# A change to a kernel

A Trainium2 kernel in raw Bass. Each change is traced through the code before it is run; then its result is given, and at the end why.

## The inputs

From the reference program:

~~~python
kernel_name = 'mk_gnn_preln_d1_gnn_r8_da53ee'
_drawn_inputs = setup_inputs
def setup_inputs(seed: int=0):
    np.random.seed(seed)
    _w = jnp.asarray
    def _rec_inputs():
        import jax
        import jax.numpy as jnp
        _gk = jax.random.key(seed)
        x = -0.000202 + 1 * jax.random.normal(jax.random.fold_in(_gk, 1), (6250, 128), jnp.float32)
        src = jax.random.randint(jax.random.fold_in(_gk, 2), (200000,), 0, 6250, jnp.int32)
        dst = jnp.minimum((6250 * jax.random.uniform(jax.random.fold_in(_gk, 3), (200000,)) ** 2.0).astype(jnp.int32), 49999)
        _o = jnp.argsort(dst, stable=True)
        src = src[_o]
        dst = dst[_o]
        return (x, src, dst)
    x, src, dst = _rec_inputs()
    def _L0_gnn_setup():
        import jax, jax.numpy as jnp
        import numpy as np
        N_NODES = 6250
        N_EDGES = 50000
        IN_DIM = 128
        HIDDEN = 128
        OUT_DIM = 128
        MIX = 4
        def _gelu(x):
            return jax.nn.gelu(x, approximate=False)
        key = jax.random.key(seed)
        ks = jax.random.split(key, 8)
        X = jax.random.normal(ks[0], (N_NODES, IN_DIM), dtype=jnp.float32)
        edge_index = jax.random.randint(ks[1], (2, N_EDGES), 0, N_NODES, dtype=jnp.int64)
        s = lambda fan_in: 1.0 / np.sqrt(fan_in)
        W1 = jax.random.uniform(ks[2], (HIDDEN, IN_DIM), jnp.float32, -s(IN_DIM), s(IN_DIM))
        b1 = jax.random.uniform(ks[3], (HIDDEN,), jnp.float32, -s(IN_DIM), s(IN_DIM))
        WA = jax.random.uniform(ks[4], (HIDDEN, HIDDEN), jnp.float32, -s(HIDDEN), s(HIDDEN))
        WB = jax.random.uniform(ks[5], (MIX, HIDDEN), jnp.float32, -s(HIDDEN), s(HIDDEN))
        W2 = jax.random.uniform(ks[6], (OUT_DIM, 2 * HIDDEN), jnp.float32, -s(2 * HIDDEN), s(2 * HIDDEN))
        b2 = jax.random.uniform(ks[7], (OUT_DIM,), jnp.float32, -s(2 * HIDDEN), s(2 * HIDDEN))
        return {'X': X, 'edge_index': edge_index, 'W1': W1, 'b1': b1, 'WA': WA, 'WB': WB, 'W2': W2, 'b2': b2}
    _L0_gnn_all = _L0_gnn_setup()
    _L0_gnn_in = {k: v for k, v in _L0_gnn_all.items() if k in ('W1', 'b1', 'WA', 'WB', 'W2', 'b2')}
    del _L0_gnn_all
    return {'x': x, 'src': src, 'dst': dst, 'L0_gnn_W1': _L0_gnn_in['W1'], 'L0_gnn_b1': _L0_gnn_in['b1'], 'L0_gnn_WA': _L0_gnn_in['WA'], 'L0_gnn_WB': _L0_gnn_in['WB'], 'L0_gnn_W2': _L0_gnn_in['W2'], 'L0_gnn_b2': _L0_gnn_in['b2']}
def setup_inputs(seed=0):
    import zlib
    import numpy as np
    out = dict(_drawn_inputs(seed))
    spreads = {}
    factors = {'L0_gnn_b1': 6.811, 'L0_gnn_WA': 8.0, 'L0_gnn_WB': 8.0}
    for name, (base, spread) in spreads.items():
        noise = np.random.default_rng([zlib.crc32(name.encode()), seed]).standard_normal(out[name].shape)
        drawn = base * np.exp(spread * noise) if base else spread * noise
        out[name] = jnp.asarray(drawn.astype(out[name].dtype))
    for name, factor in factors.items():
        out[name] = (out[name] * factor).astype(out[name].dtype)
    return out
~~~

## The kernel

This version passes the check below. Parts that the changes do not touch are left out, as marked.

~~~python
import concourse.bass as bass
from concourse import mybir
from contextlib import ExitStack
from functools import partial
P = 128
N = 6250
E = 200000
D = 128
MIX = 4
NT = -(-N // P)
NCH = -(-NT // 4)
EARLY = 10
AHEAD = 6
G = 2
GPS = 7
U = GPS * G
STEPS = -(-E // (P * U))
ET = STEPS * U
NG = ET // G
GP = 112
GC = NG // GP
W = 24
PASSES = -(-N // W)
NACC = N + W
MS = 3
ROW = D + MIX
RS = ROW + 1
PAD_DST = 1 << 20
CG = 4
CT = NT * CG * G
CN = 416
CW = 8
AW = CN + CW
PL = MIX + 1
SPL = 3
WROWS = MIX * SPL
EXACT = 256
AB = 7
NAB = NT // AB
S1 = NT
S2 = PL * NAB
assert CT + (S1 + S2) * U == ET and NAB * AB == NT and AB <= GPS
EPS = 1e-5
RSQRT_BITS = 0x5F3759DF
assert NG == GP * GC and NACC >= NT * P
def gnn_kernel(nc, x, src_e, dst_e, dst_g, w1t, b1, wat, wbt, w2t, b2, out):
    f32 = mybir.dt.float32
    i32 = mybir.dt.int32
    i16 = mybir.dt.int16
    bf16 = mybir.dt.bfloat16
    f16 = mybir.dt.float16
    ALU = mybir.AluOpType
    ACT = mybir.ActivationFunctionType
    AX = mybir.AxisListType
    ctx = ExitStack()
    with ctx:
        def sb(name, shape, dt=f32):
            return ctx.enter_context(nc.sbuf_tensor(name, shape, dt))
        def sem(name):
            return ctx.enter_context(nc.semaphore(name))
        table = nc.dram_tensor("node_table", [NT * P, ROW], f32, kind="Internal").ap()
        parts = nc.dram_tensor("product_parts", [PL, NT, P, SPL * P], bf16, kind="Internal").ap()
        own = nc.dram_tensor("own_part", [P, NT, D], f32, kind="Internal").ap()
        most_d = nc.dram_tensor("largest_counts", [P], f32, kind="Internal").ap()
        sums_d = nc.dram_tensor("mix_sums", [MIX + 1, NT * P], f32, kind="Internal").ap()
        weights_d = nc.dram_tensor("mix_weights", [WROWS, NT * P], bf16, kind="Internal").ap()
        bounds = nc.dram_tensor("window_bounds", [2, NG], i32, kind="Internal").ap()
        counts = sb("counts", [P, NT, AW], bf16)
        x_sb = counts[:, :, :].rearrange("p a n -> p (a n)").bitcast(f32)[:, 0:NT * D]\
            .rearrange("p (a d) -> p a d", d=D)
        words = counts[:, :, :].rearrange("p a n -> p (a n)").bitcast(f32)
        def behind_x(at, size):
            return words[:, NT * D + at:NT * D + at + size]
        ident = behind_x(0, P)
        w1_sb = behind_x(P, D)
# ... lines 76 to 80 left out
        weights = behind_x(0, NT * P // 2).bitcast(bf16)[0:WROWS, :]
        sums_n = behind_x(NT * P // 2, PL * NT).rearrange("p (m a) -> p m a", m=PL)
        acc = sb("acc", [P, PL, NACC])
        accs = acc[0:PL, MIX, :]
        edges = sb("edges", [P, 2, ET], i32)
        src_i, dst_i = edges[:, 0, :], edges[:, 1, :]
        dloc = dst_i.bitcast(f32)
        gmin = sb("gmin", [GP, GC], i32)
        gmax = sb("gmax", [GP, GC], i32)
        gspan = sb("gspan", [GP, GC], i32)
        key_a = sb("key_a", [P, CT])
        key_b = sb("key_b", [P, CT])
        zero = sb("zero", [P, P], bf16)
        iota_a = sb("iota_a", [P, NT * CW], f16)
        iota_b = sb("iota_b", [P, P], bf16)
        hot_a = sb("hot_a", [P, 2, G, NT * CW], bf16)
        choose = hot_a[0:WROWS, :, :, :].rearrange("p b t n -> p (b t n)")[:, 0:MIX * P]\
            .rearrange("p (m n) -> p m n", m=MIX)
        hot_b = sb("hot_b", [P, 2, G, P], bf16)
        most = sb("most", [P, NAB])
        most_p = sb("most_p", [P, 1])
        marks = sb("marks", [1, 4])
        flag = sb("flag", [1, 1], i32)
        span = sb("span", [1, 1], i32)
        idx = sb("idx", [P, U], i32)
        ring = sb("ring", [P, U, RS])
        mask = sb("mask", [P, MS, G, MIX + 1, W])
        iota = sb("iota", [P, MIX + 1, W])
        wb_sb = sb("wb_sb", [P, MIX])
        w2a_sb = sb("w2a_sb", [P, D])
        b1_sb = sb("b1_sb", [P, 1])
        done = sb("done", [P, 1])
        row = sb("row", [P, 2, 4, ROW])
        work = acc[:, MIX - 1, 0:12 * 4 * P].rearrange("p (k n) -> p k n", k=12)
        z = [work[:, i, :].rearrange("p (a d) -> p a d", d=D) for i in (0, 1)]
        hn = [work[:, i, :] for i in (2, 3)]
        ht = [work[:, i, :] for i in (4, 5, 6)]
        gu = [work[:, i, :] for i in (7, 8)]
        gh = [work[:, i, :] for i in (9, 10)]
        stats = work[:, 11, 0:6 * NT].rearrange("p (a s) -> p a s", s=6)
        newton = work[:, 11, 6 * NT:7 * NT]
        room = sb("room", [P, MIX * 4 * P])
        dstg = room[0:GP, 0:GC * G * P].bitcast(i32).rearrange("p (c e) -> p c e", c=GC)
        base_b = room[:, 0:NG].bitcast(i32)
        spans = room[0:1, NG:2 * NG].bitcast(i32)
        tops = room[0:1, 2 * NG:2 * NG + S1 * CG]
        cf = room[:, 0:PL * P].rearrange("p (m d) -> p m d", m=PL)
        rest = room[:, PL * P:2 * PL * P].rearrange("p (m d) -> p m d", m=PL)
        crow = room[:, 2 * PL * P:2 * PL * P + ROW]
        most_r = room[0:1, 2 * PL * P + ROW:2 * PL * P + ROW + P]
        c3 = row[:, :, :, :].rearrange("p b a d -> p (b a d)").bitcast(bf16)[:, 0:PL * SPL * P]\
            .rearrange("p (m s d) -> p m s d", m=PL, s=SPL)
        after_most = 2 * PL * P + ROW + P
        base = room[0:1, after_most:after_most + NG // 2].bitcast(i16)
        base_c = room[0:1, after_most + NG // 2:after_most + (NG + S1 * CG) // 2].bitcast(i16)
        cbuf = room[:, :].bitcast(bf16)[:, 0:AB * SPL * P].rearrange("p (a s d) -> p a s d", a=AB, s=SPL)
        res = room[:, 0:8 * D].rearrange("p (b a d) -> p b a d", b=2, a=4)
        weights_n = room[:, 8 * D:8 * D + MIX * NT].rearrange("p (m a) -> p m a", m=MIX)
        left_n = room[:, 10 * D:10 * D + MIX * NT].rearrange("p (m a) -> p m a", m=MIX)
        parts_n = room[:, 12 * D:12 * D + WROWS * NT // 2].bitcast(bf16)\
            .rearrange("p (m s a) -> p m s a", m=MIX, s=SPL)
        unit = room[:, 15 * D:16 * D]
        fa = [row[:, i, :, :].rearrange("p a d -> p (a d)") for i in (0, 1)]
        ps = ctx.enter_context(nc.psum_tensor("ps", [P, 8, 512], f32))
        XQ = [0, 4, 12, 20, 28, 36, 44, NT]
        XP = len(XQ) - 1
        ld_x = [sem(f"ld_x{i}") for i in range(XP)]
        ld_w = sem("ld_w")
        ld_b2 = sem("ld_b2")
        ld_src = sem("ld_src")
# ... lines 151 to 178 left out
        own_loaded = [sem(f"own_loaded{i}") for i in range(4)]
        marks_ready = sem("marks_ready")
        plane_set = sem("plane_set")
        hots_ready = sem("hots_ready")
# ... lines 183 to 198 left out
        most_loaded = sem("most_loaded")
        moved = sem("moved")
        cleared = sem("cleared")
        flag_ready = sem("flag_ready")
# ... lines 203 to 221 left out
        def tiles(c):
            return range(4 * c, min(4 * c + 4, NT))
        def cols(c):
            return slice(512 * c, 512 * c + P * len(tiles(c)))
        def x_part(c):
            return next(q for q in range(XP) if 4 * c < XQ[q + 1])
        def gather_step(pool, n):
            for j in range(GPS):
                pool.wait_ge(idx_ready, GPS * n + j + 1)
                pool.nop(nofuse=True)
                for s in range(G * j, G * j + G):
                    pool.indirect_dma_start(
                        out=ring[:, s, 0:ROW], out_offset=None, in_=table,
                        in_offset=bass.IndirectOffsetOnAxis(ap=idx[:, s:s + 1], axis=0),
                    ).then_inc(gathered[s], 16)
        def index_copy(act, tile, n, j):
            act.wait_ge(group_summed, GPS * n + j + 1)
            nc.scalar.activation(idx[:, G * j:G * j + G], src_i[:, bass.ds(tile + G * j, G)],
                                 ACT.Copy).then_inc(idx_ready, 1)
        def h_rows(act, c):
            k = len(tiles(c))
            act.wait_ge(rows_ready, c + 1)
            if c >= 2:
                act.wait_ge(row_stored[c % 2], 16 * (c // 2))
            nc.scalar.activation(row[:, c % 2, 0:k, 0:D],
                                 ps[:, 4 + c % 2, 0:P * k].rearrange("p (a d) -> p a d", d=D),
                                 ACT.Copy).then_inc(h_copied, 1)
        def node_gelu(act, c):
            k = P * len(tiles(c))
            act.wait_ge(node_ready, c + 1)
            if c >= 2:
                act.wait_ge(out_ready, c - 1)
            nc.scalar.activation(fa[c % 2][:, 0:k], acc[:, 0, cols(c)], ACT.Gelu).then_inc(fa_ready, 1)
        def results(act, c):
            k = len(tiles(c))
            act.wait_ge(out_ready, c + 1)
            if c >= 2:
                act.wait_ge(res_stored[c % 2], 16 * (c // 2))
            nc.scalar.activation(res[:, c % 2, 0:k, :], ps[:, 6 + c % 2, 0:P * k].rearrange("p (a d) -> p a d", d=D),
                                 ACT.Copy).then_inc(res_ready, 1)
        def table_rows(v, c):
            k = len(tiles(c))
            v.wait_ge(rows_ready, c + 1)
            if c >= 2:
                v.wait_ge(row_stored[c % 2], 16 * (c // 2))
            nc.vector.tensor_copy(row[:, c % 2, 0:k, D:ROW],
                                  ps[:, 6, 0:MIX * k].rearrange("p (a m) -> p a m", m=MIX))\
                .then_inc(t_copied, 1)
            v.wait_ge(own_ready, c + 1)
            v.wait_ge(b2_added, c + 1)
            nc.vector.tensor_tensor(x_sb[:, 4 * c:4 * c + k, :], x_sb[:, 4 * c:4 * c + k, :],
                                    ps[:, 7, 0:P * k].rearrange("p (a d) -> p a d", d=D),
                                    ALU.add).then_inc(own_added, 1)
        def window_starts(v, regs, row, first, largest):
            v.load(regs, row[:, bass.ds(first, len(regs))])
            return [v.snap(reg, min_val=0, max_val=largest) for reg in regs]
        start_regs = [nc.vector.alloc_register(f"start_{j}") for j in range(GPS)]
        start_regs_c = [nc.vector.alloc_register(f"start_in_a_{g}") for g in range(CG)]
        def scatter_step(v, tile, group, n, between):
            def masks(j):
                for t in range(G):
                    s = G * j + t
                    v.wait_ge(gathered[s], 16 * n + 16)
                    last = nc.vector.scalar_tensor_tensor(
                        mask[:, j % MS, t, :, :], iota[:, :, :], dloc[:, bass.ds(tile + s, 1)],
                        ring[:, s, D:D + MIX + 1][:, :, None].to_broadcast([P, MIX + 1, W]),
                        ALU.is_equal, ALU.mult)
                last.then_inc(masks_ready, 1)
            starts = window_starts(v, start_regs, base, group, N)
            def add(j):
                v.wait_ge(group_summed, GPS * n + GPS + j + 1)
                v.wait_ge(added, GPS * n + j + 1)
                at = acc[:, :, bass.ds(starts[j], W)]
                nc.vector.tensor_tensor(at, at, ps[:, j % MS, 0:PL * W].rearrange("p (m w) -> p m w", w=W),
                                        ALU.add).then_inc(added, 1)
            for j in range(GPS):
                masks(j)
                if j >= MS - 1:
                    add(j - MS + 1)
                if j in between:
                    between[j]()
            for j in range(GPS - MS + 1, GPS):
                add(j)
        def hots(v, i, g):
            for t in range(G):
                at = bass.ds(G * (CG * i + g) + t, 1)
                nc.vector.tensor_scalar(hot_b[:, g % 2, t, :], iota_b[:, :], key_b[:, at], None, ALU.is_equal)
                last = nc.vector.tensor_scalar(hot_a[:, g % 2, t, :], iota_a[:, :], key_a[:, at], None, ALU.is_equal)
            last.then_inc(hots_ready, 1)
        def add_counts(v, i, g, starts):
            v.wait_ge(counted, CG * i + g + 1)
            v.wait_ge(counts_added, CG * i + g + 1)
            at = counts[:, :, bass.ds(starts[g], CW)]
            nc.vector.tensor_tensor(at, at, ps[:, 3 + g % 2, 0:NT * CW].rearrange("p (a w) -> p a w", w=CW),
                                    ALU.add).then_inc(counts_added, 1)
        def project(pe, c):
            pe.wait_ge(own_loaded[c // 4], 16)
            if c >= 2:
                pe.wait_ge(res_ready, c - 1)
            k = len(tiles(c))
            nc.tensor.matmul(ps[:, 6 + c % 2, 0:P * k], unit, x_sb[:, 4 * c:4 * c + k, :].rearrange("p a d -> p (a d)"),
                             start=True, stop=False)
            pe.wait_ge(fa_ready, c + 1)
            for j in range(k):
                o = ps[:, 6 + c % 2, P * j:P * j + P]
                last = nc.tensor.matmul(o, fa[c % 2][:, P * j:P * j + P], w2a_sb[:, :], start=False, stop=(j == k - 1))
            last.then_inc(out_ready, 1)
        def spread_weights(pe, c, h):
            t = 2 * c + h
            if t >= 3:
                pe.wait_ge(prod_ready, t - 2)
            for b in range(2):
                last = nc.tensor.matmul(ps[:, 2 * (t % 3) + b, 0:P * len(tiles(c))], choose[:, 2 * h + b, :],
                                        weights[:, P * 4 * c:P * 4 * c + P * len(tiles(c))], start=True, stop=True)
            last.then_inc(spread, 1)
        def node_rows(pe, c):
            if c >= 2:
                pe.wait_ge(h_copied, c - 1)
            pe.wait_ge(gu_ready, c + 1)
            for j in range(len(tiles(c))):
                nc.tensor.transpose(ps[:, 4 + c % 2, P * j:P * j + P], ht[c % 3][:, P * j:P * j + P], ident)
            if c > 0:
                pe.wait_ge(t_copied, c)
            for j in range(len(tiles(c))):
                m = MIX * j
                last = nc.tensor.matmul(ps[:, 6, m:m + MIX], gu[c % 2][:, P * j:P * j + P],
# ... lines 348 to 351 left out
            pe.wait_ge(gh_ready, c + 1)
            for j in range(len(tiles(c))):
                last = nc.tensor.matmul(ps[:, 7, P * j:P * j + P], gh[c % 2][:, P * j:P * j + P], w2b_sb,
                                        start=True, stop=True)
            last.then_inc(own_ready, 1)
        def sum_step(pe, n, between):
            for j in range(GPS):
                pe.wait_ge(masks_ready, GPS * n + j + 1)
                o = ps[:, j % MS, :]
                for t in range(G):
# ... lines 362 to 369 left out
        def count(pe, i, g):
            pe.wait_ge(hots_ready, CG * i + g + 1)
            for t in range(G):
                last = nc.tensor.matmul(ps[:, 3 + g % 2, 0:NT * CW], hot_b[:, g % 2, t, :], hot_a[:, g % 2, t, :],
                                        start=(t == 0), stop=(t == G - 1))
            last.then_inc(counted, 1)
        def general_path(eng, step):
            eng.wait_ge(flag_ready, 1)
            flagged = eng.value_load(flag[0:1, 0:1], min_val=0, max_val=1)
            with eng.If(flagged >= 1):
                widest = eng.value_load(span[0:1, 0:1], min_val=0, max_val=N)
                with eng.Fori(0, PASSES) as q:
                    with eng.If(widest >= q * W):
                        with eng.Fori(0, STEPS) as i:
                            step(eng, i, S1 + S2 + q * STEPS + i)
        def table_stored(eng):
            eng.wait_ge(row_stored[0], 16 * ((NCH + 1) // 2))
            eng.wait_ge(row_stored[1], 16 * (NCH // 2))
        def load_parts(sp_, m0, m1):
            with sp_.Fori(m0, m1) as m:
                with sp_.Fori(0, NAB) as ab:
                    sp_.wait_ge(multiplied, NAB * m + ab + 1)
                    sp_.dma_start(cbuf.rearrange("p a s d -> p a (s d)"),
                                  parts[bass.ds(m, 1), bass.ds(AB * ab, AB), :, :]
                                  .rearrange("m a p x -> p (m a) x")).then_inc(cbuf_loaded, 16)
        def store(sp_, c):
            k = len(tiles(c))
            sp_.wait_ge(res_ready, c + 1)
            sp_.dma_start(out[:, 4 * c:4 * c + k, :], res[:, c % 2, 0:k, :]).then_inc(res_stored[c % 2], 16)
        @block.sync
        def _(sp_):
# ... lines 401 to 406 left out
            sp_.dma_start(b1_sb[:, :], b1).then_inc(ld_w, 16)
            sp_.dma_start(b2_sb, b2.to_broadcast([P, D])).then_inc(ld_b2, 16)
            sp_.dma_start(dstg, dst_g).then_inc(ld_dstg, 16)
            for q in range(2, XP):
# ... lines 411 to 416 left out
            sp_.wait_ge(st_bounds, 32)
            sp_.dma_start(base_b, bounds[0:1, :].to_broadcast([P, NG])).then_inc(ld_base, 16)
            sp_.dma_start(spans, bounds[1:2, :]).then_inc(ld_base, 16)
            for c in range(NCH):
                k = len(tiles(c))
                sp_.wait_ge(h_copied, c + 1)
                sp_.wait_ge(t_copied, c + 1)
                sp_.dma_start(table[cols(c), :].rearrange("(a p) d -> p a d", p=P),
                              row[:, c % 2, 0:k, :]).then_inc(row_stored[c % 2], 16)
                sp_.wait_ge(own_added, c + 1)
                sp_.dma_start(own[:, 4 * c:4 * c + k, :], x_sb[:, 4 * c:4 * c + k, :])\
                    .then_inc(own_stored[c >= EARLY], 16)
            sp_.sem_inc(parts_free, 1)
            table_stored(sp_)
            sp_.wait_ge(marks_ready, 1)
            sp_.dma_start(crow, table[0:P, :]).then_inc(crow_loaded, 16)
            with sp_.Fori(1, NT) as i:
                sp_.wait_ge(products_made, i)
                sp_.dma_start(crow, table[bass.ds(P * i, P), :]).then_inc(crow_loaded, 16)
                sp_.wait_ge(part_lo, i)
                sp_.dma_start(parts[:, bass.ds(i - 1, 1), :, :].rearrange("m a p x -> p (m a) x"),
                              c3.rearrange("p m s d -> p m (s d)")).then_inc(parts_stored, 16)
                sp_.wait_ge(parts_stored, 16 * i)
# ... lines 440 to 448 left out
            sp_.dma_start(most_r, most_d.rearrange("(a p) -> a p", a=1)).then_inc(most_loaded, 16)
            load_parts(sp_, 1, PL)
            sp_.wait_ge(edges_done, 1)
            sp_.wait_ge(multiplied, S2 + 1)
            sp_.dma_start(sums_d, accs[:, 0:NT * P]).then_inc(sums_stored, 16)
            sp_.wait_ge(sums_stored, 16)
            sp_.dma_start(sums_n, sums_d.rearrange("r (p a) -> p r a", a=NT)).then_inc(sums_loaded, 16)
            sp_.wait_ge(weights_ready, 1)
            sp_.dma_start(weights_d.rearrange("r (p a) -> p r a", a=NT),
                          parts_n.rearrange("p m s a -> p (m s) a")).then_inc(weights_stored, 16)
            sp_.wait_ge(weights_stored, 16)
            sp_.dma_start(weights, weights_d).then_inc(weights_loaded, 16)
            for q in range(4):
                a = slice(16 * q, min(16 * q + 16, NT))
                sp_.dma_start(x_sb[:, a, :], own[:, a, :]).then_inc(own_loaded[q], 16)
            for c in range(NCH):
                store(sp_, c)
            sp_.wait_ge(res_stored[0], 16 * ((NCH + 1) // 2))
            sp_.wait_ge(res_stored[1], 16 * (NCH // 2))
        @block.gpsimd
        def _(pool):
            pool.memset(ident, 0.0).then_inc(consts, 1)
            pool.iota(iota[:, :, :], [[0, MIX + 1], [1, W]], base=0, channel_multiplier=0,
                      allow_small_or_imprecise_dtypes=True).then_inc(consts, 1)
            pool.iota(iota_a[:, :], [[1, NT * CW]], base=0, channel_multiplier=0,
                      allow_small_or_imprecise_dtypes=True).then_inc(consts, 1)
            pool.iota(iota_b[:, :], [[1, P]], base=0, channel_multiplier=0,
                      allow_small_or_imprecise_dtypes=True).then_inc(consts, 1)
            pool.wait_ge(consts, 4)
            pool.affine_select(out=ident, in_=ident, compare_op=ALU.not_equal, fill=1.0,
                               base=0, pattern=[[-1, P]], channel_multiplier=1).then_inc(consts, 1)
            pool.memset(ring[:, :, ROW:RS], 1.0).then_inc(consts, 1)
            pool.memset(zero[:, :], 0.0).then_inc(consts, 1)
            clear = [acc[:, m, NACC * q // 3:NACC * (q + 1) // 3] for m in (*range(MIX - 1), MIX) for q in range(3)]
            assert len(clear) == NCH - 1
            for c in range(NCH):
                if c == 0:
                    pool.wait_ge(ld_b2, 16)
                else:
                    pool.memset(clear[c - 1], 0.0).then_inc(zeroed, 1)
                k = len(tiles(c))
                pool.wait_ge(z_ready, c + 1)
                pool.tensor_tensor(x_sb[:, 4 * c:4 * c + k, :], x_sb[:, 4 * c:4 * c + k, :],
                                   b2_sb[:, None, :].to_broadcast([P, k, D]), ALU.add).then_inc(b2_added, 1)
            pool.wait_ge(own_stored[0], 16 * EARLY)
            pool.memset(words[:, 0:4 * EARLY * D], 0.0).then_inc(zeroed, 1)
            pool.sem_inc(group_summed, GPS)
            for first in (added, counts_added, rest_made, multiplied, product_added):
                pool.sem_inc(first, 1)
            table_stored(pool)
            with pool.Fori(0, S1 + S2) as i:
                gather_step(pool, i)
            general_path(pool, lambda eng, i, n: gather_step(eng, n))
            pool.wait_ge(edges_done, 1)
            pool.memset(unit, 0.0).then_inc(chosen, 1)
            pool.memset(choose[:, :, :], 1.0).then_inc(chosen, 1)
            pool.wait_ge(chosen, 2)
            pool.affine_select(out=unit, in_=unit, compare_op=ALU.not_equal, fill=1.0,
                               base=0, pattern=[[-1, P]], channel_multiplier=1).then_inc(chosen, 1)
            pool.affine_select(out=choose[:, :, :], in_=choose[:, :, :], compare_op=ALU.is_ge, fill=0.0,
                               base=0, pattern=[[-SPL, MIX], [0, P]], channel_multiplier=1).then_inc(chosen, 1)
            pool.wait_ge(chosen, 4)
            pool.affine_select(out=choose[:, :, :], in_=choose[:, :, :], compare_op=ALU.is_ge, fill=0.0,
                               base=SPL - 1, pattern=[[SPL, MIX], [0, P]], channel_multiplier=-1).then_inc(chosen, 1)
            for c in range(NCH):
                pool.wait_ge(prod_ready, 2 * c + 2)
                pool.tensor_tensor(acc[:, 0:2, cols(c)], acc[:, 0:2, cols(c)], acc[:, 2:4, cols(c)],
                                   ALU.add).then_inc(pair_ready, 1)
        @block.scalar
        def _(act):
            def normalise(c):
                act.wait_ge(stats_ready, x_part(c) + 1)
                if c >= 2:
                    act.wait_ge(zt_ready, c - 1)
                for j, a in enumerate(tiles(c)):
                    last = nc.scalar.activation(z[c % 2][:, j, :], x_sb[:, a, :], ACT.Identity,
                                                scale=rstd[:, a:a + 1], bias=mv[:, a, 0:1])
                last.then_inc(z_ready, 1)
            normalise(0)
            act.wait_ge(ld_w, 96)
            for c in range(NCH + 3):
                if c + 1 < NCH:
                    normalise(c + 1)
                if c < NCH:
                    k = P * len(tiles(c))
                    act.wait_ge(zt_ready, c + 1)
                    if c >= 2:
# ... lines 536 to 555 left out
            act.wait_ge(ld_src, 16)
            act.wait_ge(marks_ready, 1)
            nc.scalar.activation(cf[:, MIX, :], iota_b[:, :], ACT.Copy, scale=0.0).then_inc(plane_set, 1)
            act.wait_ge(plane_set, 1)
            nc.scalar.activation(cf[:, MIX, MIX:PL], ring[:, 0, ROW:RS], ACT.Copy).then_inc(plane_set, 1)
            act.wait_ge(plane_set, 2)
            def split_step(i):
# ... lines 563 to 579 left out
            with act.Fori(1, S1) as i:
                split_step(i)
            split_step(S1)
            with act.Fori(1, S2) as i:
                for j in range(GPS):
                    index_copy(act, CT + U * S1 + U * i, S1 + i, j)
            def index_step(eng, i, n):
                for j in range(GPS):
                    index_copy(eng, U * i, n, j)
            general_path(act, index_step)
# ... lines 590 to 598 left out
        def _(v):
            link_count = [0]
            def link(ins):
                ins.then_inc(dve, 1)
                link_count[0] += 1
            def chained():
                v.wait_ge(dve, link_count[0])
            def statistics(a0, a1, part):
                v.wait_ge(ld_x[part], 16)
                for a in range(a0, a1):
                    link(nc.vector.bn_stats(stats[:, a, :], x_sb[:, a, :]))
                chained()
                for a in range(a0, a1):
                    link(nc.vector.bn_aggr(mv[:, a, :], stats[:, a, :]))
                chained()
                var, r = mv[:, a0:a1, 1], rstd[:, a0:a1]
                link(nc.vector.tensor_scalar_add(var, var, EPS))
                chained()
                link(nc.vector.tensor_scalar(r.bitcast(i32), var.bitcast(i32), 1, None, ALU.logical_shift_right))
                chained()
                link(nc.vector.tensor_scalar(r.bitcast(i32), r.bitcast(i32), -1.0, float(RSQRT_BITS),
                                             ALU.mult, ALU.add))
                for _ in range(3):
                    chained()
                    link(nc.vector.tensor_tensor(newton[:, a0:a1], r, r, ALU.mult))
                    chained()
                    link(nc.vector.scalar_tensor_tensor(newton[:, a0:a1], newton[:, a0:a1], -0.5, var,
                                                        ALU.mult, ALU.mult))
                    chained()
                    link(nc.vector.scalar_tensor_tensor(r, newton[:, a0:a1], 1.5, r, ALU.add, ALU.mult))
                chained()
                mean = mv[:, a0:a1, 0]
                nc.vector.scalar_tensor_tensor(mean, mean, -1.0, r, ALU.mult, ALU.mult).then_inc(stats_ready, 1)
            for q in (0, 1):
                statistics(XQ[q], XQ[q + 1], q)
            for c in range(NCH + 3):
                if c % 2 == 0 and c // 2 + 2 < XP:
                    q = c // 2 + 2
                    statistics(XQ[q], XQ[q + 1], q)
                if c == 1:
                    v.wait_ge(ld_dstg, 16)
                    nc.vector.tensor_reduce(gmin[:, :], dstg, axis=AX.X, op=ALU.min)
                    link(nc.vector.tensor_reduce(gmax[:, :], dstg, axis=AX.X, op=ALU.max))
                    chained()
                    nc.vector.tensor_tensor(gspan[:, :], gmax[:, :], gmin[:, :], ALU.subtract)\
                        .then_inc(bounds_ready, 1)
                if c >= 3:
                    table_rows(v, c - 3)
            v.wait_ge(ld_base, 32)
            v.wait_ge(ld_dst, 16)
            v.wait_ge(ld_src, 16)
            link(nc.vector.tensor_tensor(dloc.rearrange("p (g t) -> p g t", t=G),
                                         dst_i.rearrange("p (g t) -> p g t", t=G),
                                         base_b[:, :, None].to_broadcast([P, NG, G]), ALU.subtract))
            link(nc.vector.tensor_reduce(span[:, :], spans, axis=AX.X, op=ALU.max))
            link(nc.vector.tensor_reduce(marks[:, 0:1], spans, axis=AX.X, op=ALU.max))
            link(nc.vector.tensor_reduce(marks[:, 1:2], spans[:, 0:S1 * CG], axis=AX.X, op=ALU.max))
            link(nc.vector.tensor_tensor(tops, base_b[0:1, 0:S1 * CG], spans[:, 0:S1 * CG], ALU.add))
            link(nc.vector.tensor_scalar(key_a[:, :].bitcast(i32), src_i[:, 0:CT], P.bit_length() - 1, None,
                                         ALU.logical_shift_right))
            chained()
            link(nc.vector.tensor_reduce(marks[:, 2:3], tops, axis=AX.X, op=ALU.max))
            chained()
            link(nc.vector.tensor_copy(base, base_b[0:1, :]))
            nc.vector.tensor_scalar_min(base_c, base_b[0:1, 0:S1 * CG], float(CN)).then_inc(marks_ready, 1)
            link(nc.vector.scalar_tensor_tensor(key_b[:, :], key_a[:, :].bitcast(i32), -float(P), src_i[:, 0:CT],
                                                ALU.mult, ALU.add))
            link(nc.vector.scalar_tensor_tensor(key_a[:, :], key_a[:, :].bitcast(i32), float(CW), dloc[:, 0:CT],
                                                ALU.mult, ALU.add))
            link(nc.vector.memset(acc[:, MIX - 1, :], 0.0))
            v.wait_ge(own_stored[1], 16 * (NCH - EARLY))
            link(nc.vector.memset(words[:, 4 * EARLY * D:], 0.0))
            v.wait_ge(zeroed, NCH)
            v.wait_ge(marks_ready, 1)
            chained()
            with v.Fori(0, S1) as i:
                starts = window_starts(v, start_regs_c, base_c, CG * i, CN)
                def leave_rest():
                    v.wait_ge(part_hi, i + 1)
                    nc.vector.tensor_tensor(rest, cf, c3[:, :, 0, :], ALU.subtract).then_inc(rest_made, 1)
                def last_part():
                    v.wait_ge(part_mid, i + 1)
                    v.wait_ge(rest_made, i + 2)
                    nc.vector.tensor_tensor(c3[:, :, 2, :], rest, c3[:, :, 1, :], ALU.subtract).then_inc(part_lo, 1)
                scatter_step(v, CT + U * i, S1 * CG + GPS * i, i, {
                    0: lambda: hots(v, i, 0),
                    1: lambda: hots(v, i, 1),
                    2: lambda: (add_counts(v, i, 0, starts), hots(v, i, 2)),
                    4: lambda: (leave_rest(), add_counts(v, i, 1, starts), hots(v, i, 3)),
                    5: lambda: add_counts(v, i, 2, starts),
                    6: lambda: add_counts(v, i, 3, starts),
                })
                last_part()
            def product_steps(m0, m1):
                with v.Fori(m0, m1) as m:
                    with v.Fori(0, NAB) as ab:
                        u = NAB * m + ab
                        n = S1 + u
                        if m1 == 1:
                            nc.vector.tensor_reduce(most[:, bass.ds(ab, 1)], counts[:, bass.ds(AB * ab, AB), 0:CN],
                                                    axis=AX.XY, op=ALU.max).then_inc(most_made, 1)
                        scatter_step(v, CT + U * n, S1 * CG + GPS * n, n, {})
                        v.wait_ge(multiplied, u + 2)
                        v.wait_ge(added, GPS * (n + 1) + 1)
                        at = acc[:, bass.ds(m, 1), 0:CN].rearrange("p m n -> p (m n)")
                        nc.vector.tensor_tensor(at, at, ps[:, 5, 0:CN], ALU.add).then_inc(product_added, 1)
                        v.wait_ge(product_added, u + 2)
                        v.nop(nofuse=True)
            v.wait_ge(counts_added, S1 * CG + 1)
            product_steps(0, 1)
            v.wait_ge(most_made, NAB)
            nc.vector.tensor_reduce(most_p[:, :], most[:, :], axis=AX.X, op=ALU.max).then_inc(most_ready, 1)
            product_steps(1, PL)
            v.wait_ge(most_loaded, 16)
            link(nc.vector.tensor_reduce(marks[:, 3:4], most_r, axis=AX.X, op=ALU.max))
            chained()
            for q, least in enumerate((W, CW, CN, EXACT)):
                link(nc.vector.tensor_scalar(marks[:, q:q + 1], marks[:, q:q + 1], float(least), None, ALU.is_ge))
            chained()
            nc.vector.tensor_reduce(flag[:, :], marks[:, :], axis=AX.X, op=ALU.max).then_inc(flag_ready, 1)
            v.wait_ge(flag_ready, 1)
            flagged = v.value_load(flag[0:1, 0:1], min_val=0, max_val=1)
            with v.If(flagged >= 1):
                nc.vector.memset(acc[:, 0:MIX, :], 0.0).then_inc(cleared, 1)
                nc.vector.memset(accs, 0.0).then_inc(cleared, 1)
                v.wait_ge(cleared, 2)
                widest = v.value_load(span[0:1, 0:1], min_val=0, max_val=N)
                with v.Fori(0, PASSES) as q:
                    with v.If(widest >= q * W):
                        with v.Fori(0, STEPS) as i:
                            scatter_step(v, U * i, GPS * i, S1 + S2 + q * STEPS + i, {})
                        nc.vector.tensor_scalar(base, base, float(W), float(N), ALU.add, ALU.min).then_inc(moved, 1)
                        nc.vector.tensor_scalar_add(iota[:, :, :], iota[:, :, :], float(W)).then_inc(moved, 1)
                        v.wait_ge(moved, 2 * q + 2)
                        v.nop(nofuse=True)
            nc.vector.memset(done[:, :], 0.0).then_inc(edges_done, 1)
            v.wait_ge(sums_loaded, 16)
            count = sums_n[:, MIX, :]
            link(nc.vector.tensor_scalar_max(count, count, 1.0))
            chained()
            link(nc.vector.reciprocal(count, count))
            chained()
            link(nc.vector.tensor_tensor(weights_n, sums_n[:, 0:MIX, :],
                                         count[:, None, :].to_broadcast([P, MIX, NT]), ALU.mult))
            chained()
            link(nc.vector.tensor_copy(parts_n[:, :, 0, :], weights_n))
            chained()
            link(nc.vector.tensor_tensor(left_n, weights_n, parts_n[:, :, 0, :], ALU.subtract))
            chained()
            link(nc.vector.tensor_copy(parts_n[:, :, 1, :], left_n))
            chained()
            nc.vector.tensor_tensor(parts_n[:, :, 2, :], left_n, parts_n[:, :, 1, :], ALU.subtract)\
                .then_inc(weights_ready, 1)
            for c in range(NCH + 1):
                if c < NCH:
                    k = P * len(tiles(c))
                    v.wait_ge(ga_ready, c + 1)
                    for h in range(2):
# ... lines 757 to 766 left out
        def _(pe):
            pe.wait_ge(consts, 7)
            pe.wait_ge(ld_w, 96)
            for c in range(NCH + 3):
                if c < NCH:
                    pe.wait_ge(z_ready, c + 1)
                    if c >= 2:
                        pe.wait_ge(hn_ready, c - 1)
                    for j in range(len(tiles(c))):
                        last = nc.tensor.transpose(ps[:, c % 2, P * j:P * j + P], z[c % 2][:, j, :], ident)
                    last.then_inc(zt_ready, 1)
                if 1 <= c < NCH + 1:
                    b = c - 1
                    k = P * len(tiles(b))
                    pe.wait_ge(hn_ready, b + 1)
                    if b >= 1:
                        pe.wait_ge(ht_ready, b)
                    nc.tensor.matmul(ps[:, 2, 0:k], w1_sb, hn[b % 2][:, 0:k], start=True, stop=True)\
                        .then_inc(h_ready, 1)
                if 2 <= c < NCH + 2:
                    b = c - 2
                    k = P * len(tiles(b))
                    pe.wait_ge(ht_ready, b + 1)
                    if b >= 1:
                        pe.wait_ge(gu_ready, b)
                    nc.tensor.matmul(ps[:, 3, 0:k], wa_sb, ht[b % 3][:, 0:k], start=True, stop=True)\
                        .then_inc(u_ready, 1)
                if c >= 3:
                    node_rows(pe, c - 3)
            for q in range(MS):
                last = nc.tensor.matmul(ps[:, q, MIX * W:PL * W], zero[:, :], zero[:, 0:W], start=True, stop=True)
            with pe.Fori(0, S1) as i:
                sum_step(pe, i, {1: lambda: count(pe, i, 0), 2: lambda: count(pe, i, 1),
                                 3: lambda: count(pe, i, 2), 5: lambda: count(pe, i, 3)})
            pe.wait_ge(counts_added, S1 * CG + 1)
            with pe.Fori(0, PL) as m:
                with pe.Fori(0, NAB) as ab:
                    u = NAB * m + ab
                    def multiply(a):
                        if a == 0:
                            pe.wait_ge(cbuf_loaded, 16 * u + 16)
                            pe.wait_ge(product_added, u + 1)
                        for part in range(SPL):
                            last = nc.tensor.matmul(
                                ps[:, 5, 0:CN], cbuf[:, a, part, :],
                                counts[:, bass.ds(AB * ab + a, 1), 0:CN].rearrange("p a n -> p (a n)"),
                                start=(a == 0 and part == 0), stop=(a == AB - 1 and part == SPL - 1))
                        if a == AB - 1:
                            last.then_inc(multiplied, 1)
                    sum_step(pe, S1 + u, {a: partial(multiply, a) for a in range(AB)})
            general_path(pe, lambda eng, i, n: sum_step(eng, n, {}))
            pe.wait_ge(weights_loaded, 16)
            pe.wait_ge(chosen, 5)
            pe.wait_ge(edges_done, 1)
            for c in range(NCH + 2):
                if c < NCH:
                    spread_weights(pe, c, 0)
                    spread_weights(pe, c, 1)
                if c >= 2:
                    project(pe, c - 2)
_OUT = "out_dram"
def kernel(x, src, dst, L0_gnn_W1, L0_gnn_b1, L0_gnn_WA, L0_gnn_WB, L0_gnn_W2, L0_gnn_b2):
# ... lines 829 to 832 left out
    def by_partition(a):
        return _np.ascontiguousarray(a.reshape(-1, P, *a.shape[1:]).swapaxes(0, 1))
# ... lines 835 to 851 left out
    for name, a in laid_out.items():
        arrays[f"in_{name}"] = a = _np.ascontiguousarray(a)
        args.append(nc.dram_tensor(f"in_{name}", a.shape, _mybir.dt.from_np(a.dtype), kind="ExternalInput").ap())
    out = nc.dram_tensor(_OUT, (P, NT, D), _mybir.dt.float32, kind="ExternalOutput").ap()
# ... lines 856 to 859 left out
~~~

## The check

Each version is built for the chip and then run in the instruction-level simulator with its race detector on. The run must end, and the outputs must be finite and agree with the reference within bounds. A version can fail by a data race, a semaphore race, a deadlock, NaN or inf, wrong values, a read of memory that it has not written, or a refusal by the build. The simulator fills memory that was never written with NaN and refuses most reads of bytes that still belong to an earlier tile.

## Change 1, to the kernel above

~~~diff
--- before.py
+++ after.py
@@ -38,6 +38,9 @@
 AB = 7
 NAB = NT // AB
 S1 = NT
+LINE = 8
+FIRST = NT * CG // GPS
+assert FIRST * GPS == NT * CG
 S2 = PL * NAB
 assert CT + (S1 + S2) * U == ET and NAB * AB == NT and AB <= GPS
 EPS = 1e-5
@@ -131,8 +134,8 @@
         c3 = row[:, :, :, :].rearrange("p b a d -> p (b a d)").bitcast(bf16)[:, 0:PL * SPL * P]\
             .rearrange("p (m s d) -> p m s d", m=PL, s=SPL)
         after_most = 2 * PL * P + ROW + P
-        base = room[0:1, after_most:after_most + NG // 2].bitcast(i16)
-        base_c = room[0:1, after_most + NG // 2:after_most + (NG + S1 * CG) // 2].bitcast(i16)
+        base = room[0:1, after_most:after_most + STEPS * LINE // 2].bitcast(i16).rearrange("p (s w) -> p s w", w=LINE)
+        base_c = sb("base_c", [1, S1, LINE], i16)
         cbuf = room[:, :].bitcast(bf16)[:, 0:AB * SPL * P].rearrange("p (a s d) -> p a s d", a=AB, s=SPL)
         res = room[:, 0:8 * D].rearrange("p (b a d) -> p b a d", b=2, a=4)
         weights_n = room[:, 8 * D:8 * D + MIX * NT].rearrange("p (m a) -> p m a", m=MIX)
@@ -272,12 +275,12 @@
             nc.vector.tensor_tensor(x_sb[:, 4 * c:4 * c + k, :], x_sb[:, 4 * c:4 * c + k, :],
                                     ps[:, 7, 0:P * k].rearrange("p (a d) -> p a d", d=D),
                                     ALU.add).then_inc(own_added, 1)
-        def window_starts(v, regs, row, first, largest):
-            v.load(regs, row[:, bass.ds(first, len(regs))])
-            return [v.snap(reg, min_val=0, max_val=largest) for reg in regs]
-        start_regs = [nc.vector.alloc_register(f"start_{j}") for j in range(GPS)]
-        start_regs_c = [nc.vector.alloc_register(f"start_in_a_{g}") for g in range(CG)]
-        def scatter_step(v, tile, group, n, between):
+        def window_starts(v, regs, lines, line, largest, used):
+            v.load(regs, lines[:, bass.ds(line, 1), :].rearrange("p s w -> p (s w)"))
+            return [v.snap(reg, min_val=0, max_val=largest) for reg in regs[:used]]
+        start_regs = [nc.vector.alloc_register(f"start_{j}") for j in range(LINE)]
+        start_regs_c = [nc.vector.alloc_register(f"start_in_a_{g}") for g in range(LINE)]
+        def scatter_step(v, tile, line, n, between):
             def masks(j):
                 for t in range(G):
                     s = G * j + t
@@ -287,7 +290,7 @@
                         ring[:, s, D:D + MIX + 1][:, :, None].to_broadcast([P, MIX + 1, W]),
                         ALU.is_equal, ALU.mult)
                 last.then_inc(masks_ready, 1)
-            starts = window_starts(v, start_regs, base, group, N)
+            starts = window_starts(v, start_regs, base, line, N, GPS)
             def add(j):
                 v.wait_ge(group_summed, GPS * n + GPS + j + 1)
                 v.wait_ge(added, GPS * n + j + 1)
@@ -644,6 +647,8 @@
                         .then_inc(bounds_ready, 1)
                 if c >= 3:
                     table_rows(v, c - 3)
+            link(nc.vector.memset(base[:, :, GPS:LINE], 0))
+            link(nc.vector.memset(base_c[:, :, CG:LINE], 0))
             v.wait_ge(ld_base, 32)
             v.wait_ge(ld_dst, 16)
             v.wait_ge(ld_src, 16)
@@ -659,8 +664,9 @@
             chained()
             link(nc.vector.tensor_reduce(marks[:, 2:3], tops, axis=AX.X, op=ALU.max))
             chained()
-            link(nc.vector.tensor_copy(base, base_b[0:1, :]))
-            nc.vector.tensor_scalar_min(base_c, base_b[0:1, 0:S1 * CG], float(CN)).then_inc(marks_ready, 1)
+            link(nc.vector.tensor_copy(base[:, :, 0:GPS], base_b[0:1, :].rearrange("p (s w) -> p s w", w=GPS)))
+            nc.vector.tensor_scalar_min(base_c[:, :, 0:CG], base_b[0:1, 0:S1 * CG].rearrange("p (s w) -> p s w", w=CG),
+                                        float(CN)).then_inc(marks_ready, 1)
             link(nc.vector.scalar_tensor_tensor(key_b[:, :], key_a[:, :].bitcast(i32), -float(P), src_i[:, 0:CT],
                                                 ALU.mult, ALU.add))
             link(nc.vector.scalar_tensor_tensor(key_a[:, :], key_a[:, :].bitcast(i32), float(CW), dloc[:, 0:CT],
@@ -672,7 +678,7 @@
             v.wait_ge(marks_ready, 1)
             chained()
             with v.Fori(0, S1) as i:
-                starts = window_starts(v, start_regs_c, base_c, CG * i, CN)
+                starts = window_starts(v, start_regs_c, base_c, i, CN, CG)
                 def leave_rest():
                     v.wait_ge(part_hi, i + 1)
                     nc.vector.tensor_tensor(rest, cf, c3[:, :, 0, :], ALU.subtract).then_inc(rest_made, 1)
@@ -680,7 +686,7 @@
                     v.wait_ge(part_mid, i + 1)
                     v.wait_ge(rest_made, i + 2)
                     nc.vector.tensor_tensor(c3[:, :, 2, :], rest, c3[:, :, 1, :], ALU.subtract).then_inc(part_lo, 1)
-                scatter_step(v, CT + U * i, S1 * CG + GPS * i, i, {
+                scatter_step(v, CT + U * i, FIRST + i, i, {
                     0: lambda: hots(v, i, 0),
                     1: lambda: hots(v, i, 1),
                     2: lambda: (add_counts(v, i, 0, starts), hots(v, i, 2)),
@@ -697,7 +703,7 @@
                         if m1 == 1:
                             nc.vector.tensor_reduce(most[:, bass.ds(ab, 1)], counts[:, bass.ds(AB * ab, AB), 0:CN],
                                                     axis=AX.XY, op=ALU.max).then_inc(most_made, 1)
-                        scatter_step(v, CT + U * n, S1 * CG + GPS * n, n, {})
+                        scatter_step(v, CT + U * n, FIRST + n, n, {})
                         v.wait_ge(multiplied, u + 2)
                         v.wait_ge(added, GPS * (n + 1) + 1)
                         at = acc[:, bass.ds(m, 1), 0:CN].rearrange("p m n -> p (m n)")
@@ -726,7 +732,7 @@
                 with v.Fori(0, PASSES) as q:
                     with v.If(widest >= q * W):
                         with v.Fori(0, STEPS) as i:
-                            scatter_step(v, U * i, GPS * i, S1 + S2 + q * STEPS + i, {})
+                            scatter_step(v, U * i, i, S1 + S2 + q * STEPS + i, {})
                         nc.vector.tensor_scalar(base, base, float(W), float(N), ALU.add, ALU.min).then_inc(moved, 1)
                         nc.vector.tensor_scalar_add(iota[:, :, :], iota[:, :, :], float(W)).then_inc(moved, 1)
                         v.wait_ge(moved, 2 * q + 2)
~~~

### Trace

1. The diff, in order.
 - Constants: `LINE = 8`, `FIRST = NT * CG // GPS`, plus an assert.
 - Views: `base` becomes [1, 112, 8] i16 inside `room`; `base_c` becomes its own SBUF tensor [1, 49, 8] i16.
 - `window_starts` loads one line of 8 into 8 registers and snaps the first `used`; both register lists grow to 8.
 - `scatter_step` takes a line index instead of a group index.
 - Two linked VectorE memsets of the pad lanes stand before `v.wait_ge(ld_base, 32)`.
 - The copies into `base` and `base_c` write lanes 0:7 and 0:4 only.
 - Callers pass `i`, `FIRST + i`, `FIRST + n` and `i`.

2. Constants. U = 14 and STEPS = ceil(200000 / 1792) = 112, so ET = 1568 and NG = 784 = 112 * 7. NT * CG = 196 and 196 / 7 = 28, so FIRST = 28 and the assert holds. S1 = 49, NAB = 7, S2 = 35, and CT = 392.

3. Line indices: does each step read the same starts as before? The old group was `S1 * CG + GPS * i` = 196 + 7i, which is line 28 + i, lanes 0..6. For i = 0 that is line 28, for i = 48 line 76. Product steps have n = 49..83, so lines 77..111, the last of 112. The flagged path had group 7i and now has line i, 0..111. For `base_c`, old start 4i becomes line i of 49, with lanes 0..3. All agree. `regs[:used]` gives 7 and 4 starts, and `starts[6]` and `starts[3]` are the largest uses.

4. Copy shapes: `base[:, :, 0:GPS]` is [1, 112, 7] against 784 elements split as 112 by 7. `base_c[:, :, 0:CG]` is [1, 49, 4] against 196. Both match. Values up to 6250 fit in i16.

5. Space for `base_c`: 784 bytes per partition are added. Summing the printed `sb` sizes: counts 41552, acc 125480, edges 12544, gmin/gmax/gspan 84, keys 3136, zero 256, iota_a 784, iota_b 256, hot_a 3136, hot_b 1024, most to span 56, idx 56, ring 7448, mask 2880, iota 480, wb_sb to done 536, row 4224, room 8192. The total is 212124 before and 212908 after. The Trainium skill's SBUF page gives about 208 KiB usable, 212992 bytes. Against that rounded figure this leaves 84 bytes without padding; allocation padding is not printed and lines 76 to 80 are left out, so a refusal for space stays possible but unproven.

6. Where `base` lies in `room`: `after_most` = 2 * 5 * 128 + 132 + 128 = 1540 words. Its length is 112 * 8 / 2 = 448 words, so it spans 1540..1987 of 2048. It fits. Other views on partition 0 are: `dstg` 0..1791, `base_b` 0..783, `spans` 784..1567, `tops` 1568..1763, `crow` 1280..1411, `most_r` 1412..1539, `cbuf` 0..1343, `unit` 1920..2047.

7. Later neighbours. `crow`, `most_r` and `cbuf` end at or below word 1539, so the loops do not touch `base`. `unit` overlaps `base` at 1920..1987, but its `pool.memset(unit, 0.0)` follows `pool.wait_ge(edges_done, 1)`, which VectorE raises after its last `scatter_step`. Closed.

8. `dstg` against the new memset: `dstg` is read by the two reductions at c == 1 on VectorE. The `gmax` one is linked and chained, and later statistics wait further on the same in-order queue before the memset. No hazard there.

9. `spans` against the new memset: who else writes these bytes? The pad of line s is the high half of word 1540 + 4s + 3. Lines 0..6 give words 1543, 1547, 1551, 1555, 1559, 1563 and 1567, all inside `spans` (784..1567). The DMA `sp_.dma_start(spans, bounds[1:2, :]).then_inc(ld_base, 16)` writes those same bytes on partition 0.

10. Does a wait order them? The DMA starts after `sp_.wait_ge(st_bounds, 32)`, and nothing from the memset reaches that wait: `bounds_ready` was raised back at c == 1. On the other side the memset `link(nc.vector.memset(base[:, :, GPS:LINE], 0))` stands one statement group before `v.wait_ge(ld_base, 32)`, the only printed VectorE wait on that DMA. So these two waits force neither the memset before the DMA nor the DMA before the memset.

11. Could the loop above order them indirectly? `table_rows` waits on `row_stored[c % 2]` from DMAs that the sync queue issues after the `spans` DMA. That proves more than that the `spans` DMA was issued: these stores have 128 partitions and so use all 16 engines, and the Trainium skill's page on DMA says that an engine's semaphore increment lands only after every earlier write from that engine, so their full counts show that the `spans` data has landed. The full count for `spans` is `ld_base` at 32, waited for after the memset, but it is not the only proof. What stays unordered is the memset against VectorE's own later reads of `spans` and write of `tops`, with no `chained()` between them: on `spans`, a write against reads on 14 bytes.

12. Was this hazard in the old code? There `base` also overlapped `spans` and `tops`, but its first write was `link(nc.vector.tensor_copy(base, base_b[0:1, :]))`, after `ld_base` and after the chained reads of both. The memset is what moves a first write ahead of that wait.

13. Numerical effect. Span values are at most N = 6250, so their high halves are zero and a memset after the DMA leaves the same value. The `tops` write later replaces the pads of lines 7..55 with upper halves of fp32 values. Pads go only to registers that are never snapped, so starts stay right. Wrong values or NaN are therefore not expected; the access conflict remains.

14. `base_c` pads: a private tensor, with lanes 4..7 zeroed under a link and lanes 0..3 written before `marks_ready`, which VectorE waits for before the loop. All 8 lanes are written before the loads. The memsets are i16 writes in SBUF, legal for VectorE. Closed.

15. Weighing: indices, shapes and pads hold. The tight space is a possible refusal; the pad memset of `base` has no `chained()` between it and VectorE's own reads of `spans` and write of `tops`, so a race report is the expected first failure.

Verdict before the run: it fails with a data race (chance of passing: 9 in 100).

### Result

The version was refused by the build.

~~~text
AssertionError: ran out of SBUF while allocating tensor base_c (dt.int16[1, 49, 8]); need 784B, have 448B (base=228896, top=229344)
  line 862, in kernel: gnn_kernel(nc, *args, out)
  line 138, in gnn_kernel: base_c = sb("base_c", [1, S1, LINE], i16)
  line 61, in sb: return ctx.enter_context(nc.sbuf_tensor(name, shape, dt))
~~~

## Trying a fix

The message: `base_c`, int16 [1, 49, 8], needs 49 * 8 * 2 = 784B; between base=228896 and top=229344 lie 448B, so 336B are missing. Change 1 moved `base_c` out of `room` into its own tensor and padded four starts to `LINE` lanes. After `base` ends at word 1988, `room` has 60 words left, too few for 98 or 196. Only CG = 4 lanes are used, already a power of two: [1, S1, CG] needs 392B, keeps one line per step and needs no pads. Shrinking the tensor is the only small cure, since `base` must keep 112 lines. The pad memset of `base` also precedes `v.wait_ge(ld_base, 32)` and VectorE's reads of `spans`, with no `chained()` between. It must follow the chained reads of `spans` and `tops`.

~~~diff
--- before.py
+++ after.py
@@ -136,5 +136,5 @@
         after_most = 2 * PL * P + ROW + P
         base = room[0:1, after_most:after_most + STEPS * LINE // 2].bitcast(i16).rearrange("p (s w) -> p s w", w=LINE)
-        base_c = sb("base_c", [1, S1, LINE], i16)
+        base_c = sb("base_c", [1, S1, CG], i16)
         cbuf = room[:, :].bitcast(bf16)[:, 0:AB * SPL * P].rearrange("p (a s d) -> p a s d", a=AB, s=SPL)
         res = room[:, 0:8 * D].rearrange("p (b a d) -> p b a d", b=2, a=4)
@@ -280,5 +280,5 @@
             return [v.snap(reg, min_val=0, max_val=largest) for reg in regs[:used]]
         start_regs = [nc.vector.alloc_register(f"start_{j}") for j in range(LINE)]
-        start_regs_c = [nc.vector.alloc_register(f"start_in_a_{g}") for g in range(LINE)]
+        start_regs_c = [nc.vector.alloc_register(f"start_in_a_{g}") for g in range(CG)]
         def scatter_step(v, tile, line, n, between):
             def masks(j):
@@ -648,6 +648,4 @@
                 if c >= 3:
                     table_rows(v, c - 3)
-            link(nc.vector.memset(base[:, :, GPS:LINE], 0))
-            link(nc.vector.memset(base_c[:, :, CG:LINE], 0))
             v.wait_ge(ld_base, 32)
             v.wait_ge(ld_dst, 16)
@@ -665,4 +663,5 @@
             link(nc.vector.tensor_reduce(marks[:, 2:3], tops, axis=AX.X, op=ALU.max))
             chained()
+            link(nc.vector.memset(base[:, :, GPS:LINE], 0))
             link(nc.vector.tensor_copy(base[:, :, 0:GPS], base_b[0:1, :].rearrange("p (s w) -> p s w", w=GPS)))
             nc.vector.tensor_scalar_min(base_c[:, :, 0:CG], base_b[0:1, 0:S1 * CG].rearrange("p (s w) -> p s w", w=CG),
~~~

392B fit in 448B, 56B to spare, unless a left-out line allocates more SBUF. The four registers match four lanes. The moved memset comes after `ld_base` and after the chained reads of `spans` and `tops`; its link is waited for before the loop. Remaining risks are the build's view of the three-dimensional `base`, the load of 8 lanes and the fourteenth and later register; indices and values agree with the passing kernel. Chance of passing: 84 in 100.

The patched version passed the check.

The run confirms that 392B fit and the left-out lines leave room for them; it was not on a chip. The patch cures the refusal. It gives up `LINE` lanes for `base_c`; the moved memset was not tested alone. "Shrinking the tensor is the only small cure" is false: `iota` holds the same W values in MIX + 1 planes, and one plane would free 384B. "the fourteenth and later register" does not follow from the two start lists: they hold 8 + 4 = 12.

## Why change 1 failed

The deciding rule is SBUF capacity: a tensor of its own takes its row's bytes on every partition, though one row is used, while a view of `room` takes none. The limit comes from the message and the Trainium skill's SBUF page; that one row costs space on all partitions is how the allocator reserves SBUF. Before the change `base_c` was such a view, so these lines could not run out of space.

On a chip. The build refuses this version, so no program exists and nothing reaches a chip.

The trace in hindsight. Step 5 reached the right place and stopped short. It found "84 bytes without padding" and then left a refusal "possible but unproven". Its sum of 212124 is right, but raw sizes were set against the limit. Many printed tensors are 4, 16, 28 or 56 bytes a row: `flag`, `span`, `most_p`, `b1_sb`, `done`, `gmin`. Rounding rows up to 32 bytes, a unit that no printed line states, would add 260, more than the 84 that step 5 counted. The refusal was not proven, but such rounding made it the likelier outcome.

Step 15 then ranked the race first, though a build refusal comes before any run.

Step 6 gives its list as the other views of `room` on partition 0, but it leaves out `cf`, `rest`, `res`, `weights_n`, `left_n` and `parts_n`. So step 7 speaks only of `unit` as a later overlap with `base`. `parts_n`, words 1536 to 1829, overlaps it too; this is harmless, since VectorE writes it after its last `scatter_step`.

The race of step 11, the pad memset against VectorE's own reads of `spans`, is consistent with the printed waits, but no run showed it: the first version was never built, and the patched version had already moved the memset behind those reads.

To carry over. When a change turns a view of an existing buffer into its own SBUF tensor in a nearly full kernel, add up every row rounded to the allocation unit, since a one-partition tensor still takes its bytes on all 128 partitions. When only tens of bytes remain before rounding, count small tensors before forecasting any run-time fault.
